# A change to a kernel

A Trainium2 kernel in raw Bass. Each change is traced through the code before it is run; then its result is given, and at the end why.

## The inputs

From the reference program:

~~~python
kernel_name = 'mk_lm_tower_d1_tok_ids512_r4_6a2ec4'
~~~

The reference program's inputs, by name, type and shape:

~~~text
x: int32 [8, 256]
L0_tok_W: float32 [128, 50257]
L0_tok_b: float32 [128]
L0_attn_Lambda_re: float32 [64]
L0_attn_Lambda_im: float32 [64]
L0_attn_B: float32 [64, 128, 2]
L0_attn_C: float32 [128, 64, 2]
L0_attn_D: float32 [128]
L0_attn_log_step: float32 [64, 1]
L0_ffn_router_w: float32 [8, 128]
L0_ffn_router_b: float32 [8]
L0_ffn_fc1_w: float32 [8, 512, 128]
L0_ffn_fc1_b: float32 [8, 512]
L0_ffn_fc2_w: float32 [8, 128, 256]
L0_ffn_fc2_b: float32 [8, 128]
~~~

## The kernel

This version passes the check below. Parts that the changes do not touch are left out, as marked.

~~~python
from contextlib import ExitStack
import numpy as np
import concourse.bass as bass
from concourse import mybir
F32 = mybir.dt.float32
BF16 = mybir.dt.bfloat16
I32 = mybir.dt.int32
U32 = mybir.dt.uint32
ALU = mybir.AluOpType
ACT = mybir.ActivationFunctionType
AX = mybir.AxisListType
P = 128
D = 128
SEQ = 256
NT = 16
GT = 4
NG = NT // GT
GW = GT * P
TOKENS = NT * P
NE = 8
XE = NE + 1
K = 2
HID = 256
W1 = 2 * HID + 4
WE = W1 + 2 * D
# ... lines 26 to 30 left out
EPS = 1e-5
# ... lines 32 to 34 left out
PI = 3.141592653589793
ROOT_GUESS = float(0x5F3759DF)
ROOT_SERIES = [-63 / 256, 35 / 128, -5 / 16, 3 / 8, -1 / 2, 1.0]
NR = len(ROOT_SERIES)
TWO_PI_1 = 6.28125
TWO_PI_2 = 2028.0 / 2 ** 20
# ... lines 41 to 47 stand in the diff
EARLY = FULL[1]
# ... lines 49 to 55 stand in the diff
    return i % 2 if i >= MIXED else 0
def bank_user(i):
    earlier = [t for t in range(i) if sides(t) == sides(i)]
    return earlier[-1] if earlier else None
def lm_tower(nc, tok, emb_table, emb_b, pos, prm_in, b_mat, c_mat, router_w, router_b, w_all, b2, out):
    with ExitStack() as ctx:
        def sb(name, shape, dt=F32):
            return ctx.enter_context(nc.sbuf_tensor(name, shape, dt))
        def bank(name, shape=(P, 512), dt=F32):
            return ctx.enter_context(nc.psum_tensor(name, list(shape), dt))
        def sem(name):
            return ctx.enter_context(nc.semaphore(name))
# ... lines 68 to 70 left out
        prm = sb("prm", [P, NPRM])
# ... lines 72 to 75 left out
        rw_sb = sb("rw_sb", [P, NE])
        rb_row = sb("rb_row", [1, NE])
        one_row = sb("one_row", [1, P])
# ... lines 79 to 84 left out
        ident = sb("ident", [P, P])
        ones_b = sb("ones_b", [P, P], BF16)
        before = sb("before", [P, P], BF16)
        upto = sb("upto", [P, P], BF16)
        ktab = sb("ktab", [P, SEQ + 1])
# ... lines 90 to 105 left out
        decay = sb("decay", [P, GW])
        btmp = sb("btmp", [P, 2, D])
        bbar = sb("bbar", [P, 2, D])
        bbarT = sb("bbarT", [P, 2, P])
# ... lines 110 to 129 stand in the diff
        arg8 = sb("arg8", [P, GT, 8], U32)
        pick = sb("pick", [P, K, GT, NE], BF16)
        picks = sb("picks", [P, NE])
        ptmp = sb("ptmp", [P, K, GT, NE])
# ... lines 134 to 142 left out
        done = sb("done", [XE, 1])
# ... lines 144 to 148 left out
        row_t = sb("row_t", [1, LONGEST])
# ... lines 150 to 155 left out
        warm = sb("warm", [1, 2])
# ... lines 157 to 159 left out
        w1b = [sb(f"w1b{j}", [P, W1]) for j in range(4)]
        xT = [sb(f"xT{j}", [P, P]) for j in range(2)]
        sil = [sb(f"sil{j}", [P, HID]) for j in range(2)]
        act_h = [sb(f"act_h{j}", [P, HID]) for j in range(2)]
        ysb = [sb(f"ysb{i}", [P, D]) for i in range(NTILES)]
        yres = sb("yres", [P, K, NT, D])
        ysum = sb("ysum", [P, GW])
# ... lines 167 to 182 stand in the diff
        s_dve = sem("s_dve"); s_act = sem("s_act")
        s_gath = [sem(f"s_gath{g}") for g in range(NG)]
# ... lines 185 to 193 stand in the diff
        s_tab = sem("s_tab"); s_table = sem("s_table"); s_done = sem("s_done"); s_pads = sem("s_pads")
        s_dup = sem("s_dup"); s_repeat = sem("s_repeat"); s_dest = sem("s_dest"); s_rowt = sem("s_rowt")
        s_xt = [sem(f"s_xt{i}") for i in range(NTILES)]
# ... lines 197 to 203 stand in the diff
        def group_rows(dram, first):
            return dram[first:first + GW, :].rearrange("(p j) d -> p j d", j=GT)
        @block.sync
        def _(sp):
            sp.dma_start(tok_sb[:, :], tok).then_inc(s_tok, 16)
            sp.dma_start(prm[:, :], prm_in).then_inc(s_prm, 16)
            sp.dma_start(bm[:, :, :], b_mat).then_inc(s_bc, 16)
            sp.dma_start(cm[:, :, :], c_mat).then_inc(s_bc, 16)
            sp.dma_start(rw_sb[:, :], router_w).then_inc(s_rw, 16)
            sp.dma_start(rb_row[:, :], router_b).then_inc(s_rw, 16)
            sp.dma_start(bias_f[:, :], b2).then_inc(s_b2, 16)
            sp.wait_ge(s_const, 3)
            sp.dma_start(sorted_rows[:, :].rearrange("(e q) d -> q e d", e=NE)[0:P, :, :],
                         pad[:, None, :].to_broadcast([P, NE, ROW])).then_inc(s_pads, 16)
            sp.wait_ge(s_gath[NG - 1], 16 * GT)
# ... lines 219 to 231 left out
            for part, (lo, hi) in enumerate(SPAN):
                sp.wait_ge(s_table, 2 * part + 2)
# ... lines 234 to 249 left out
        def _(pool):
# ... lines 251 to 322 left out
            def scatter_result(i):
# ... lines 324 to 329 left out
                gp.indirect_dma_start(results[:, :], bass.IndirectOffsetOnAxis(ap=target, axis=0),
                                      ysb[i][:, :], None, bounds_check=bound, oob_is_err=False
                                      ).then_inc(s_ys, 16)
# ... lines 333 to 340 left out
        def _(dve):
            v = nc.vector
            n = [0]
            def begin(ins):
                ins.then_inc(s_dve, 1)
                n[0] += 1
                return n[0]
            def settle():
                dve.wait_ge(s_dve, n[0])
            def until(mark):
                dve.wait_ge(s_dve, mark)
            def step(ins):
                begin(ins)
                settle()
            def C(i):
                return col[:, i:i + 1]
# ... lines 357 to 363 stand in the diff
                begin(v.tensor_scalar(C(PW).bitcast(I32), C(NN), 127.0, 8388608.0, ALU.add, ALU.mult))
                step(v.scalar_tensor_tensor(C(FF), C(NN), -LN2_HI, src, ALU.mult, ALU.add))
                step(v.scalar_tensor_tensor(C(FF), C(NN), -LN2_LO, C(FF), ALU.mult, ALU.add))
                step(v.tensor_tensor_scan(horner[:, :], C(FF).to_broadcast([P, NH]), taylor, EXP_TAYLOR[0],
# ... lines 368 to 390 left out
            v.scalar_tensor_tensor(cfrac[:, :], frac[:, :], -1.0, frac[:, :], ALU.mult, ALU.max).then_inc(s_frac, 1)
            def positions_bias():
# ... lines 393 to 427 stand in the diff
                def stats_of(j):
                    begin(v.bn_stats(stats[:, j, :], res[:, j, :]))
# ... lines 430 to 452 left out
                begin(v.tensor_tensor(C(Q1), C(R1), BOT, ALU.mult))
# ... lines 454 to 461 stand in the diff
                                               ALU.mult, ALU.add))
# ... lines 463 to 482 left out
                i = begin(v.tensor_tensor(w, a, var, ALU.mult))
                until(x)
# ... lines 485 to 502 stand in the diff
                v.scalar_tensor_tensor(bbar[:, 1, :], bm[:, 1, :], C(CA), btmp[:, 1, :],
                                       ALU.mult, ALU.subtract).then_inc(s_bbar, 1)
            def in_time(ap):
                return ap.rearrange("p (b q j) -> p b q j", b=2, j=GT)
            def by_tile(ap):
                return ap.rearrange("p (j b q) -> p b q j", j=GT, b=2)
            def both(ap):
# ... lines 510 to 516 stand in the diff
                v.tensor_tensor(in_time(rot[:, 1, :]), by_tile(ps_vs[:, :]), sin_b, ALU.mult).then_inc(s_rotin, 1)
# ... lines 518 to 545 stand in the diff
                for j in range(GT):
                    begin(v.max_index(arg8[:, j, :], top8[:, j, :], logit[:, j, :]))
                settle()
# ... lines 549 to 554 left out
                v.tensor_tensor(rows[:, 0, q, D + 1:ROW], top8[:, :, 0:1], top8[:, :, 1:2], ALU.subtract).then_inc(s_diff, 1)
                v.tensor_tensor(rows[:, 1, q, D + 1:ROW], top8[:, :, 1:2], top8[:, :, 0:1], ALU.subtract).then_inc(s_diff, 1)
                dve.wait_ge(s_pick, g + 1)
                step(v.tensor_reduce(picks[:, :], pick[:, :, :, :].rearrange("p k j e -> p e k j"), AX.XY, ALU.add))
                v.tensor_tensor(seen[:, g + 1, :], seen[:, g, :], picks[:, :], ALU.add).then_inc(s_seen, 1)
# ... lines 560 to 566 stand in the diff
                    v.tensor_reduce(slot[:, :, GT * g:GT * g + GT], ptmp[:, :, :, :], AX.X, ALU.add).then_inc(s_slot, 1)
                dve.wait_ge(s_slot, g + 1)
                dve.wait_ge(s_seen, g + 1)
            start_a, end_a = ends_a[:, 0:1], ends_a[:, 1:2]
            full_a, base_a, cut_a, take_a = (tab_a[:, i:i + 1] for i in range(4))
            def early_counts(part):
# ... lines 573 to 575 left out
                dve.wait_ge(s_cnt, part + 1)
# ... lines 577 to 580 left out
                dve.wait_ge(s_tiles, part + 1)
            def early_owners(part):
                n_t = SPAN[part][1] - SPAN[part][0]
                early_t = iota_t[0:NE, 0:n_t]
                dve.wait_ge(s_begin, part + 1)
# ... lines 586 to 594 left out
                v.tensor_tensor(done[0:NE, :], take_a, cut_a, ALU.subtract).then_inc(s_owner, 1)
                dve.wait_ge(s_owner, part + 1)
            def early_table(part):
                lo, hi = SPAN[part]
                dve.wait_ge(s_tab, part + 1)
                v.tensor_tensor(tile_ri[:, lo:hi], ps_tab[0:1, at_row:at_row + hi - lo], row_t[:, 0:hi - lo],
                                ALU.add).then_inc(s_table, 1)
                v.tensor_copy(tile_wi[:, lo:hi], ps_tab[0:1, at_weight:at_weight + hi - lo]).then_inc(s_table, 1)
# ... lines 603 to 605 left out
            def late_counts():
                begin(v.memset(last, float(P)))
                begin(v.memset(count, float(NTILES * P)))
                begin(v.scalar_tensor_tensor(regdone, done[:, :], -float(P), region_e[:, :], ALU.mult, ALU.add))
                settle()
                dve.wait_ge(s_cnt, 3)
                step(v.tensor_copy(tab[0:NE, 0:1], ps_tab[0:NE, 0:1]))
                step(v.tensor_tensor(tab[0:NE, 1:2], tab[0:NE, 0:1], region_e[0:NE, :], ALU.subtract))
                begin(v.tensor_scalar(last, last, float(P), None, ALU.subtract))
                step(v.tensor_scalar(tiles, count, P / 2 - 0.5, 1.0 / P, ALU.add, ALU.mult))
                step(v.tensor_scalar(tiles, tiles, MAGIC, None, ALU.add))
                v.scalar_tensor_tensor(tiles_b[:, :], tiles, MAGIC, done[:, :],
                                       ALU.subtract, ALU.add).then_inc(s_tiles, 1)
                dve.wait_ge(s_tiles, 3)
            def late_owners():
                dve.wait_ge(s_begin, 3)
                step(v.tensor_copy(ends[:, :], ps_tab[0:XE, 1:3]))
                begin(v.tensor_scalar(begun[:, :], late_t, start, None, ALU.is_ge))
                begin(v.scalar_tensor_tensor(rowbase, start, -float(P), regdone, ALU.mult, ALU.add))
                settle()
                begin(v.scalar_tensor_tensor(owner[:, :], late_t, end, begun[:, :], ALU.is_lt, ALU.mult))
                begin(v.tensor_scalar(rowval[:, :], late_t, float(P), rowbase, ALU.mult, ALU.add))
                settle()
                begin(v.scalar_tensor_tensor(rowcut[:, :], rowval[:, :], last, owner[:, :], ALU.min, ALU.mult))
                v.scalar_tensor_tensor(rowdup[:, :], rowval[:, :], last, owner[:, :],
                                       ALU.subtract, ALU.mult).then_inc(s_owner, 1)
                settle()
                dve.wait_ge(s_owner, 3)
            def late_table():
                dve.wait_ge(s_tab, 3)
                dve.wait_ge(s_dup, 1)
                v.tensor_copy(tile_ri[:, EARLY:NTILES], ps_tab[0:1, at_row:at_row + LATE]).then_inc(s_table, 1)
                v.tensor_copy(tile_wi[:, EARLY:NTILES], ps_tab[0:1, at_weight:at_weight + LATE]).then_inc(s_table, 1)
                v.tensor_scalar(repeat[:, :], ps_tab[:, at_dup:at_dup + LATE], iota_p[:, :], float(SKIP),
                                ALU.is_gt, ALU.mult).then_inc(s_repeat, 1)
            def expert_weights(i):
                at = dve.value_load(tile_wi[0:1, i:i + 1], min_val=0, max_val=(NE - 1) * WE)
                if i >= 4:
                    dve.wait_ge(s_a, 2 * i - 6)
                v.tensor_copy(w1b[i % 4][:, :], w_sb[:, bass.ds(at, W1)]).then_inc(s_wb, 1)
            def gated(i):
                for c in range(2):
                    if c == 0:
                        dve.wait_ge(s_wb, i + 1)
                        dve.wait_ge(s_lin, i + 1)
                        if i >= 2:
# ... lines 652 to 658 stand in the diff
                if i not in CHUNKS:
                    return
                c = CHUNKS.index(i)
# ... lines 662 to 667 left out
                v.tensor_scalar(gate_w[:, q], gate_t[:, q], 0.5, 0.5, ALU.mult, ALU.add).then_inc(s_gw, 1)
# ... lines 669 to 699 stand in the diff
                        dve.wait_ge(s_table, 4)
                    if i + 2 == FULL[1]:
                        dve.wait_ge(s_table, 6)
                    expert_weights(i + 2)
# ... lines 704 to 719 stand in the diff
                q = slice(GT * g, GT * g + GT)
# ... lines 721 to 727 left out
        def _(act):
# ... lines 729 to 733 left out
            a.activation(sinw[:, :], sfrac[:, :], ACT.Sin, scale=2 * PI).then_inc(s_trig, 1)
            act.wait_ge(s_frac, 2)
            a.activation(cosw[:, :], cfrac[:, :], ACT.Sin, bias=prm[:, 6:7], scale=-2 * PI).then_inc(s_trig, 1)
            act.wait_ge(s_bc, 32)
            a.activation(cmat[:, 0, :], cm[:, 0, :], ACT.Identity, scale=prm[:, NPRM - 1:NPRM]).then_inc(s_cmat, 1)
            a.activation(cmat[:, 1, :], cm[:, 1, :], ACT.Identity, scale=-2.0).then_inc(s_cmat, 1)
# ... lines 740 to 751 stand in the diff
                if g >= 2:
                    act.wait_ge(s_y, 2 * g - 2)
                a.copy(uT[:, g % 2, :], ps_uT[:, :]).then_inc(s_uT, 1)
# ... lines 755 to 781 stand in the diff
                a.copy(rows[:, 1, q, 0:D], rows[:, 0, q, 0:D]).then_inc(s_rows, 1)
            normed_u(0); copy_uT(0)
            act.wait_ge(s_bbarTp, 1)
            a.copy(bbarT[:, :, :].rearrange("p c s -> p (c s)"), ps_bT).then_inc(s_bbarT, 1)
            act.wait_ge(s_radius, 1)
            a.activation(decay[:, :].rearrange("p (b t) -> p b t", b=2),
                         ktab[:, None, 0:SEQ].to_broadcast([P, 2, SEQ]), ACT.Identity,
                         bias=col[:, 31:32], scale=0.0).then_inc(s_decay, 1)
# ... lines 790 to 806 stand in the diff
                    act.wait_ge(s_lin, i - 1)
                a.copy(xT[i % 2][:, :], ps_t[:, 0:P]).then_inc(s_te, 1)
            def gate(i):
                act.wait_ge(s_gate, i + 1)
                act.wait_ge(s_wb, i + 1)
                if i >= 2:
                    act.wait_ge(s_a, 2 * i - 2)
                for c in range(2):
                    q = slice(c * P, (c + 1) * P)
                    a.activation(sil[i % 2][:, q], ps_g[i % 2][:, q], ACT.Silu,
                                 bias=w1b[i % 4][:, 2 * HID + c:2 * HID + c + 1]).then_inc(s_sil, 1)
            def router_gates(c):
# ... lines 819 to 821 left out
                a.activation(gate_t[:, q], xt[:, q, D + 1], ACT.Tanh, scale=0.5).then_inc(s_gt, 1)
            def keep(i):
                act.wait_ge(s_op, i + 1)
                act.wait_ge(s_gw, chunk_of(i) + 1)
                a.activation(ysb[i][:, :], ps_o[sides(i)][:, 0:D], ACT.Identity, scale=gate_w[:, i:i + 1]).then_inc(s_oe, 1)
            turn_copy(0)
            turn_copy(1)
            for i in range(NTILES):
                gate(i)
                if i in CHUNKS:
# ... lines 832 to 844 stand in the diff
                act.dma_start(yres[:, 1, GT * g:GT * g + GT, :], group_rows(results, TOKENS + g * GW)).then_inc(s_yl[g], 16)
            for g in range(1, NG, 2):
                act.wait_ge(s_fin, g + 1)
                act.dma_start(group_rows(out_rows, g * GW), res[:, GT * g:GT * g + GT, :]).then_inc(s_out, 16)
        @block.tensor
        def _(pe):
            te = nc.tensor
            def turn_u(g):
                if g >= 1:
                    pe.wait_ge(s_uT, g)
                for j in range(GT):
                    pe.wait_ge(s_un, GT * g + j + 1)
                    ins = te.transpose(ps_uT[:, j * P:(j + 1) * P], un[:, j, :], ident[:, :])
                ins.then_inc(s_uTp, 1)
            def b_times_u(g):
                pe.wait_ge(s_uT, g + 1)
                if g == 0:
                    pe.wait_ge(s_bbarT, 1)
                else:
                    pe.wait_ge(s_rotin, g)
                te.matmul(ps_v[:, :], bbarT[:, 0, :], uT[:, g % 2, :], start=True, stop=True).then_inc(s_bu, 1)
                te.matmul(ps_vs[:, :], bbarT[:, 1, :], uT[:, g % 2, :], start=True, stop=True).then_inc(s_bu, 1)
            def outputs(g, h):
                if g == 0:
                    pe.wait_ge(s_cmat, 3)
                else:
                    pe.wait_ge(s_gel, 2 * g)
# ... lines 872 to 925 stand in the diff
            turn_u(0)
# ... lines 927 to 949 stand in the diff
                    pe.wait_ge(s_const, 1)
                pe.wait_ge(s_seen, part + 2)
                te.matmul(ps_tab[0:NE, 0:1], seen[:, part + 2, :], ones_b[:, 0:1], start=True, stop=True).then_inc(s_cnt, 1)
            def find_ends(part):
                n_e, n_tiles = (XE, tiles_b) if part == 2 else (NE, tiles_a)
                pe.wait_ge(s_tiles, part + 1)
                te.matmul(ps_tab[0:n_e, 1:2], before[0:n_e, 0:n_e], n_tiles[:, :], start=True, stop=True)
                te.matmul(ps_tab[0:n_e, 2:3], upto[0:n_e, 0:n_e], n_tiles[:, :],
                          start=True, stop=True).then_inc(s_begin, 1)
            def list_tiles(part):
                n_t = SPAN[part][1] - SPAN[part][0]
                pe.wait_ge(s_owner, part + 1)
                if part < 2:
                    te.matmul(ps_tab[0:1, at_row:at_row + n_t], base_a, owner_a[:, 0:n_t], start=True, stop=True)
                    te.matmul(ps_tab[0:1, at_weight:at_weight + n_t], weight_e[0:NE, :], owner_a[:, 0:n_t],
                              start=True, stop=True).then_inc(s_tab, 1)
                else:
                    te.matmul(ps_tab[0:1, at_row:at_row + n_t], one_e[:, :], rowcut[:, :], start=True, stop=True)
                    te.matmul(ps_tab[0:1, at_weight:at_weight + n_t], weight_e[:, :], owner[:, :],
                              start=True, stop=True).then_inc(s_tab, 1)
# ... lines 970 to 991 stand in the diff
            def first(i):
# ... lines 993 to 996 left out
                if i == 0:
                    pe.wait_ge(s_rotin, NG)
                for c in range(2):
# ... lines 1000 to 1013 stand in the diff
                at = pe.value_load(tile_wi[0:1, i:i + 1], min_val=0, max_val=(NE - 1) * WE)
                if bank_user(i) is None:
                    pe.wait_ge(s_gel, 2 * NG)
                    if i > 0:
                        pe.wait_ge(s_slot, NG)
                else:
                    pe.wait_ge(s_oe, bank_user(i) + 1)
                for c in range(2):
                    pe.wait_ge(s_a, 2 * i + c + 1)
# ... lines 1023 to 1026 left out
            pe.wait_ge(s_table, 2)
            pe.wait_ge(s_w, 16 * NE)
            pe.wait_ge(s_bias, 48)
            pe.wait_ge(s_ones3, 1)
# ... lines 1031 to 1041 stand in the diff
                    list_tiles(1)
                if i == FULL[0]:
                    pe.wait_ge(s_table, 4)
                if i == FULL[1]:
# ... lines 1046 to 1058 stand in the diff
    i = np.arange(D)
    exponent = np.where(i % 2 == 0, i, i + 1).astype(np.float32) / np.float32(D)
    angle = (at / np.power(np.float32(10000.0), exponent)).astype(np.float32)
    table = np.where(i % 2 == 0, np.cos(angle), np.sin(angle)).astype(np.float32)
# ... lines 1063 to 1069 stand in the diff
    import concourse.bacc as bacc
    from concourse.bass_utils import run_bass_kernel_spmd
    x = {k: np.asarray(v) for k, v in inputs.items()}
# ... lines 1073 to 1101 left out
~~~

## The check

Each version is built for the chip and then run in the instruction-level simulator with its race detector on. The run must end, and the outputs must be finite and agree with the reference within bounds. A version can fail by a data race, a semaphore race, a deadlock, NaN or inf, wrong values, a read of memory that it has not written, or a refusal by the build. The simulator fills memory that was never written with NaN and refuses most reads of bytes that still belong to an earlier tile.

## Change 1, to the kernel above

~~~diff
--- before.py
+++ after.py
@@ -41,7 +41,9 @@
 TWO_PI_3 = 2 * PI - TWO_PI_1 - TWO_PI_2
 EXP_TAYLOR = [1 / 5040, 1 / 720, 1 / 120, 1 / 24, 1 / 6, 1 / 2, 1.0, 1.0]
 NH = len(EXP_TAYLOR) - 1
-NPRM = 8 + NH + GT * NR
+NORMS = [(0, 0), (0, 1), (1, 0), (0, 2), (1, 1), (0, 3), (1, 2), (1, 3)]
+NORM_DONE = {n: 2 * c for n, c in zip(NORMS, [1, 2, 3, 4, 4, 5, 6, 7])}
+NPRM = 8 + NH + 2 * GT * NR
 AHEAD = 3
 FULL = [g * GT * K - (NE - 1) for g in (2, 3)]
 SPAN = [(0, FULL[0]), (FULL[0], FULL[1]), (FULL[1], NTILES)]
@@ -49,7 +51,7 @@
 LATE = NTILES - EARLY
 LONGEST = max(b - a for a, b in SPAN)
 CHUNKS = [0, 2, 4, FULL[0], 13, EARLY, 21, 25, 29, 33, 36, NTILES]
-MIXED = 8
+MIXED = 4
 def chunk_of(i):
     return max(c for c in range(len(CHUNKS) - 1) if CHUNKS[c] <= i)
 def sides(i):
@@ -110,20 +112,20 @@
         cmat = sb("cmat", [P, 2, D])
         diag = sb("diag", [P, P])
         res = sb("res", [P, NT, D])
-        stats = sb("stats", [P, GT, 6])
-        mv = sb("mv", [P, 2, 2, GT, 2])
-        rstd = sb("rstd", [P, 2, 2, GT])
-        root = sb("root", [P, 5, GT])
-        root_h = sb("root_h", [P, GT, NR])
-        root_p = sb("root_p", [P, GT, NR])
-        nmr = sb("nmr", [P, 2, 2, GT])
+        stats = sb("stats", [P, 2 * GT, 6])
+        mv = sb("mv", [P, len(NORMS) * GT, 2])
+        rstd = sb("rstd", [P, len(NORMS) * GT])
+        root = sb("root", [P, 5, 2 * GT])
+        root_h = sb("root_h", [P, 2 * GT, NR])
+        root_p = sb("root_p", [P, 2 * GT, NR])
+        nmr = sb("nmr", [P, len(NORMS) * GT])
         un = sb("un", [P, GT, D])
         uT = sb("uT", [P, 2, GW])
         rot = sb("rot", [P, 2, GW])
         zin = sb("zin", [P, GW])
         zst = sb("zst", [P, GW])
-        zrot = sb("zrot", [P, 2, GW])
-        gel = sb("gel", [P, GW])
+        zrot = sb("zrot", [P, 2, 2, GW])
+        gel = sb("gel", [P, 2, GW])
         rows = sb("rows", [P, K, NT, ROW])
         xnT = sb("xnT", [P, GW])
         top8 = sb("top8", [P, GT, 8])
@@ -167,16 +169,16 @@
         banks = [bank(f"bank{i}") for i in range(8)]
         ps_uT, ps_v, ps_vs = banks[0:3]
         ps_y = banks[3:5]
-        ps_xT = banks[5:7]
-        ps_lg = banks[7][:, 0:GT * NE]
-        ps_pos = banks[7][:, GT * NE:2 * GT * NE]
+        ps_xT = banks[5]
+        ps_lg = [banks[7 - g % 2][:, 0:GT * NE] for g in range(NG)]
+        ps_pos = [banks[7 - g % 2][:, GT * NE:2 * GT * NE] for g in range(NG)]
         ps_bT = banks[7][:, 2 * GT * NE:2 * GT * NE + 2 * P]
         ps_tab = banks[0]
         at_row, at_weight, at_dup = 8, 48, 128
-        ps_t = banks[6]
+        ps_t = banks[5]
         ps_g = banks[1:3]
-        ps_l = [banks[3], banks[5]]
-        ps_o = [banks[4], banks[7]]
+        ps_l = [banks[3], banks[7]]
+        ps_o = [banks[4], banks[6]]
         s_tok = sem("s_tok"); s_prm = sem("s_prm"); s_pos_in = sem("s_pos_in"); s_bc = sem("s_bc")
         s_rw = sem("s_rw"); s_b2 = sem("s_b2"); s_w = sem("s_w");
         s_ktab = sem("s_ktab"); s_rooth = sem("s_rooth"); s_ones3 = sem("s_ones3"); s_ident = sem("s_ident"); s_pool = sem("s_pool"); s_const = sem("s_const")
@@ -185,9 +187,9 @@
         s_frac = sem("s_frac"); s_trig = sem("s_trig"); s_radius = sem("s_radius"); s_decay = sem("s_decay")
         s_bbar = sem("s_bbar"); s_bbarTp = sem("s_bbarTp"); s_bbarT = sem("s_bbarT"); s_cmat = sem("s_cmat")
         s_split = sem("s_split"); s_biasp = sem("s_biasp"); s_bias = sem("s_bias")
-        s_n1 = sem("s_n1"); s_un = sem("s_un"); s_uTp = sem("s_uTp"); s_uT = sem("s_uT")
+        s_norm = sem("s_norm"); s_un = sem("s_un"); s_uTp = sem("s_uTp"); s_uT = sem("s_uT")
         s_bu = sem("s_bu"); s_rotin = sem("s_rotin"); s_zrot = sem("s_zrot"); s_y = sem("s_y")
-        s_gel = sem("s_gel"); s_n2 = sem("s_n2"); s_xn = sem("s_xn"); s_rows = sem("s_rows")
+        s_gel = sem("s_gel"); s_xn = sem("s_xn"); s_rows = sem("s_rows")
         s_xTp = sem("s_xTp"); s_xnT = sem("s_xnT"); s_lg = sem("s_lg"); s_pick = sem("s_pick")
         s_seen = sem("s_seen"); s_pos = sem("s_pos"); s_diff = sem("s_diff"); s_slot = sem("s_slot"); s_scat = [sem(f"s_scat{g}") for g in range(NG)]
         s_cnt = sem("s_cnt"); s_tiles = sem("s_tiles"); s_begin = sem("s_begin"); s_owner = sem("s_owner")
@@ -197,7 +199,7 @@
         s_tp = sem("s_tp"); s_te = sem("s_te"); s_wb = sem("s_wb"); s_gate = sem("s_gate"); s_lin = sem("s_lin")
         s_sil = sem("s_sil"); s_a = sem("s_a"); s_op = sem("s_op"); s_oe = sem("s_oe")
         s_gt = sem("s_gt"); s_gw = sem("s_gw")
-        s_ys = sem("s_ys")
+        s_ys = sem("s_ys"); s_warm = sem("s_warm")
         s_yl = [sem(f"s_yl{g}") for g in range(NG)]; s_fin = sem("s_fin"); s_out = sem("s_out")
         block = ctx.enter_context(nc.Block())
         out_rows = out.rearrange("b s d -> (b s) d")
@@ -357,7 +359,7 @@
             (STEP, RM, TH, KT, TU, HI, LO, T0, T1, R1, I1, P1, Q1, DEN, NRE, NIM, CA, CB, NN, FF, PW) = range(21)
             LR, LI, LS, DV, TOP, BOT, HALF_PI = (prm[:, i:i + 1] for i in range(7))
             taylor = prm[:, 7:7 + NH]
-            series = prm[:, 7 + NH:7 + NH + GT * NR]
+            series = prm[:, 7 + NH:7 + NH + 2 * GT * NR]
             def exp_col(dst, src):
                 step(v.tensor_scalar(C(NN), src, 1.4426950408889634, MAGIC, ALU.mult, ALU.add))
                 step(v.tensor_scalar(C(NN), C(NN), MAGIC, -126.0, ALU.subtract, ALU.max))
@@ -393,35 +395,34 @@
                 dve.wait_ge(s_pos_in, 48)
                 step(v.tensor_tensor(pos_sb[:, :, :], pos_sb[:, :, :],
                                      embb_sb[:, None, :].to_broadcast([P, GT, D]), ALU.add))
-            def scalars(which, g, done):
-                st = mv[:, which, g % 2]
-                for j in range(GT):
-                    begin(v.bn_aggr(st[:, j, :], stats[:, j, :]))
-                settle()
-                var, y, a, my, w = (root[:, i, :] for i in range(5))
-                begin(v.tensor_scalar(var, st[:, :, 1], EPS, None, ALU.add))
-                settle()
+            def norm(*which):
+                at = NORMS.index(which[0]) * GT
+                n_c = GT * len(which)
+                q = slice(at, at + n_c)
+                for j in range(n_c):
+                    begin(v.bn_aggr(mv[:, at + j, :], stats[:, j, :]))
+                settle()
+                var, y, a, my, w = (root[:, i, 0:n_c] for i in range(5))
+                step(v.tensor_scalar(var, mv[:, q, 1], EPS, None, ALU.add))
                 step(v.tensor_scalar(y.bitcast(I32), var.bitcast(I32), -0.5, ROOT_GUESS, ALU.mult, ALU.add))
                 begin(v.tensor_tensor(a, y, y, ALU.mult))
-                begin(v.scalar_tensor_tensor(my, st[:, :, 0], -1.0, y, ALU.mult, ALU.mult))
+                begin(v.scalar_tensor_tensor(my, mv[:, q, 0], -1.0, y, ALU.mult, ALU.mult))
                 settle()
                 step(v.tensor_tensor(w, a, var, ALU.mult))
-                step(v.tensor_scalar(root_h[:, :, 1:NR], w[:, :, None].to_broadcast([P, GT, NR - 1]), -1.0, None, ALU.add))
-                step(v.tensor_tensor_scan(root_p[:, :, :].rearrange("p j k -> p (j k)"),
-                                          root_h[:, :, :].rearrange("p j k -> p (j k)"), series, 0.0,
+                step(v.tensor_scalar(root_h[:, 0:n_c, 1:NR], w[:, :, None].to_broadcast([P, n_c, NR - 1]), -1.0, None, ALU.add))
+                step(v.tensor_tensor_scan(root_p[:, 0:n_c, :].rearrange("p j k -> p (j k)"),
+                                          root_h[:, 0:n_c, :].rearrange("p j k -> p (j k)"), series[:, 0:n_c * NR], 0.0,
                                           ALU.mult, ALU.add))
-                v.tensor_tensor(rstd[:, which, g % 2, :], root_p[:, :, NR - 1], y, ALU.mult).then_inc(done, 1)
-                v.tensor_tensor(nmr[:, which, g % 2, :], root_p[:, :, NR - 1], my, ALU.mult).then_inc(done, 1)
-            def embed(g):
+                v.tensor_tensor(rstd[:, q], root_p[:, 0:n_c, NR - 1], y, ALU.mult).then_inc(s_norm, 1)
+                v.tensor_tensor(nmr[:, q], root_p[:, 0:n_c, NR - 1], my, ALU.mult).then_inc(s_norm, 1)
+                dve.wait_ge(s_norm, NORM_DONE[which[-1]])
+            def embed_sums(g, at=0):
                 dve.wait_ge(s_gath[g], 16 * GT)
                 e = res[:, GT * g:GT * g + GT, :]
                 step(v.tensor_tensor(e, e, pos_sb[:, :, :], ALU.add))
                 for j in range(GT):
-                    begin(v.bn_stats(stats[:, j, :], res[:, GT * g + j, :]))
-                settle()
-                if g >= 2:
-                    dve.wait_ge(s_un, GT * (g - 1))
-                scalars(0, g, s_n1)
+                    begin(v.bn_stats(stats[:, at + j, :], res[:, GT * g + j, :]))
+                settle()
             def embed_and_radius():
                 dve.wait_ge(s_gath[0], 16 * GT)
                 e = res[:, 0:GT, :]
@@ -454,8 +455,8 @@
                 until(x)
                 begin(v.scalar_tensor_tensor(C(FF), C(NN), -LN2_LO, C(FF), ALU.mult, ALU.add))
                 settle()
-                st = mv[:, 0, 0]
-                var, y, a, my, w = (root[:, i, :] for i in range(5))
+                st = mv[:, 0:GT, :]
+                var, y, a, my, w = (root[:, i, 0:GT] for i in range(5))
                 for j in range(GT):
                     i = begin(v.bn_aggr(st[:, j, :], stats[:, j, :]))
                 x = begin(v.tensor_tensor_scan(horner[:, :], C(FF).to_broadcast([P, NH]), taylor, EXP_TAYLOR[0],
@@ -485,18 +486,18 @@
                 begin(v.scalar_tensor_tensor(C(CA), C(NRE), C(P1), C(T0), ALU.mult, ALU.add))
                 x = begin(v.scalar_tensor_tensor(C(CB), C(NRE), C(Q1), C(T1), ALU.mult, ALU.subtract))
                 until(i)
-                i = begin(v.tensor_scalar(root_h[:, :, 1:NR], w[:, :, None].to_broadcast([P, GT, NR - 1]), -1.0, None, ALU.add))
+                i = begin(v.tensor_scalar(root_h[:, 0:GT, 1:NR], w[:, :, None].to_broadcast([P, GT, NR - 1]), -1.0, None, ALU.add))
                 until(x)
                 dve.wait_ge(s_bc, 32)
                 begin(v.tensor_scalar(btmp[:, 0, :], bm[:, 1, :], C(CB), None, ALU.mult))
                 until(i)
-                i = begin(v.tensor_tensor_scan(root_p[:, :, :].rearrange("p j k -> p (j k)"),
-                                               root_h[:, :, :].rearrange("p j k -> p (j k)"), series, 0.0,
+                i = begin(v.tensor_tensor_scan(root_p[:, 0:GT, :].rearrange("p j k -> p (j k)"),
+                                               root_h[:, 0:GT, :].rearrange("p j k -> p (j k)"), series[:, 0:GT * NR], 0.0,
                                                ALU.mult, ALU.add))
                 x = begin(v.tensor_scalar(btmp[:, 1, :], bm[:, 0, :], C(CB), None, ALU.mult))
                 until(i)
-                v.tensor_tensor(rstd[:, 0, 0, :], root_p[:, :, NR - 1], y, ALU.mult).then_inc(s_n1, 1)
-                v.tensor_tensor(nmr[:, 0, 0, :], root_p[:, :, NR - 1], my, ALU.mult).then_inc(s_n1, 1)
+                v.tensor_tensor(rstd[:, 0:GT], root_p[:, 0:GT, NR - 1], y, ALU.mult).then_inc(s_norm, 1)
+                v.tensor_tensor(nmr[:, 0:GT], root_p[:, 0:GT, NR - 1], my, ALU.mult).then_inc(s_norm, 1)
                 until(x)
                 v.scalar_tensor_tensor(bbar[:, 0, :], bm[:, 0, :], C(CA), btmp[:, 0, :],
                                        ALU.mult, ALU.add).then_inc(s_bbar, 1)
@@ -510,7 +511,7 @@
                 return ap.rearrange("p (q j) -> p q j", j=GT)[:, None, :, :].to_broadcast([P, 2, SEQ // GT, GT])
             cos_b = both(cosw[:, 0:SEQ])
             sin_b = both(sinw[:, 0:SEQ])
-            def scan(g):
+            def scan_in(g):
                 dve.wait_ge(s_bu, 2 * g + 1)
                 begin(v.tensor_tensor(in_time(rot[:, 0, :]), by_tile(ps_v[:, :]), cos_b, ALU.mult))
                 dve.wait_ge(s_bu, 2 * g + 2)
@@ -518,28 +519,28 @@
                 settle()
                 dve.wait_ge(s_rotin, g + 1)
                 step(v.tensor_tensor(zin[:, :], rot[:, 0, :], rot[:, 1, :], ALU.add))
+            def scan_out(g):
                 if g == 0:
                     dve.wait_ge(s_decay, 2)
+                else:
+                    dve.wait_ge(s_zrot, 2 * g)
                 step(v.tensor_tensor_scan(zst[:, :], decay[:, :], zin[:, :], 0.0, ALU.mult, ALU.add))
-                if g >= 1:
-                    dve.wait_ge(s_y, 2 * g)
-                v.tensor_tensor(by_tile(zrot[:, 0, :]), in_time(zst[:, :]), cos_b, ALU.mult).then_inc(s_zrot, 1)
-                v.tensor_tensor(by_tile(zrot[:, 1, :]), in_time(zst[:, :]), sin_b, ALU.mult).then_inc(s_zrot, 1)
-            def add_gelu(g):
+                if g >= 2:
+                    dve.wait_ge(s_y, 2 * g - 2)
+                v.tensor_tensor(by_tile(zrot[:, g % 2, 0, :]), in_time(zst[:, :]), cos_b, ALU.mult).then_inc(s_zrot, 1)
+                v.tensor_tensor(by_tile(zrot[:, g % 2, 1, :]), in_time(zst[:, :]), sin_b, ALU.mult).then_inc(s_zrot, 1)
+            def gelu_sums(g, at=0):
                 for h in range(2):
                     dve.wait_ge(s_gel, 2 * g + h + 1)
                     t = GT * g + 2 * h
                     e = res[:, t:t + 2, :].rearrange("p j d -> p (j d)")
-                    step(v.tensor_tensor(e, e, gel[:, h * SEQ:(h + 1) * SEQ], ALU.add))
+                    step(v.tensor_tensor(e, e, gel[:, g % 2, h * SEQ:(h + 1) * SEQ], ALU.add))
                     for j in range(2 * h, 2 * h + 2):
-                        begin(v.bn_stats(stats[:, j, :], res[:, GT * g + j, :]))
-                settle()
-                if g >= 2:
-                    dve.wait_ge(s_xn, GT * (g - 1))
-                scalars(1, g, s_n2)
+                        begin(v.bn_stats(stats[:, at + j, :], res[:, GT * g + j, :]))
+                settle()
             def choose(g):
                 dve.wait_ge(s_lg, g + 1)
-                logit = ps_lg.rearrange("p (j e) -> p j e", e=NE)
+                logit = ps_lg[g].rearrange("p (j e) -> p j e", e=NE)
                 for j in range(GT):
                     begin(v.max(top8[:, j, :], logit[:, j, :]))
                 settle()
@@ -560,7 +561,7 @@
             def find_slots(g):
                 dve.wait_ge(s_pos, g + 1)
                 step(v.tensor_tensor(ptmp[:, :, :, :],
-                                     ps_pos[:, None, :].to_broadcast([P, K, GT * NE])
+                                     ps_pos[g][:, None, :].to_broadcast([P, K, GT * NE])
                                      .rearrange("p k (j e) -> p k j e", e=NE),
                                      pick[:, :, :, :], ALU.mult))
                 with nc.allow_low_precision(reason="row numbers are exact integers"):
@@ -652,7 +653,7 @@
                             dve.wait_ge(s_op, i - 1)
                     dve.wait_ge(s_sil, 2 * i + c + 1)
                     q = slice(c * P, (c + 1) * P)
-                    v.scalar_tensor_tensor(act_h[i % 2][:, q], ps_l[sides(i)][:, q],
+                    v.scalar_tensor_tensor(act_h[i % 2][:, q], ps_l[i % 2][:, q],
                                            w1b[i % 4][:, 2 * HID + 2 + c:2 * HID + 3 + c],
                                            sil[i % 2][:, q], ALU.add, ALU.mult).then_inc(s_a, 1)
             def weigh(i):
@@ -669,31 +670,44 @@
             positions_bias()
             dve.wait_ge(s_rooth, 1)
             embed_and_radius()
-            embed(1)
-            scan(0)
-            embed(2)
-            add_gelu(0)
-            scan(1)
+            embed_sums(1)
+            norm((0, 1))
+            scan_in(0)
+            scan_out(0)
+            scan_in(1)
+            scan_out(1)
+            gelu_sums(0)
+            norm((1, 0))
+            embed_sums(2)
+            gelu_sums(1, GT)
+            norm((0, 2), (1, 1))
             choose(0)
-            embed(3)
+            embed_sums(3)
             find_slots(0)
-            add_gelu(1)
-            scan(2)
+            norm((0, 3))
             choose(1)
+            scan_in(2)
             find_slots(1)
+            scan_out(2)
             early_counts(0)
-            add_gelu(2)
+            scan_in(3)
+            scan_out(3)
             early_owners(0)
-            scan(3)
+            gelu_sums(2)
+            norm((1, 2))
             early_table(0)
-            choose(2)
+            gelu_sums(3)
+            norm((1, 3))
             dve.wait_ge(s_table, 2)
             dve.wait_ge(s_w, 16 * NE)
             expert_weights(0)
+            choose(2)
             expert_weights(1)
             find_slots(2)
             early_counts(1)
-            add_gelu(3)
+            choose(3)
+            early_owners(1)
+            find_slots(3)
             for i in range(NTILES):
                 if i + 2 < NTILES:
                     if i + 2 == FULL[0]:
@@ -704,16 +718,11 @@
                 gated(i)
                 weigh(i)
                 if i == 0:
-                    early_owners(1)
+                    early_table(1)
+                    late_counts()
                 if i == 1:
-                    early_table(1)
-                    choose(3)
+                    late_owners()
                 if i == 2:
-                    find_slots(3)
-                    late_counts()
-                if i == 3:
-                    late_owners()
-                if i == 4:
                     late_table()
             for g in range(NG):
                 dve.wait_ge(s_yl[g], 32)
@@ -740,12 +749,13 @@
             act.wait_ge(s_ident, 1)
             a.activation(diag[:, :], ident[:, :], ACT.Identity, scale=prm[:, 3:4]).then_inc(s_cmat, 1)
             def normed_u(g):
-                act.wait_ge(s_n1, 2 * g + 2)
+                act.wait_ge(s_norm, NORM_DONE[0, g])
+                c = NORMS.index((0, g)) * GT
                 for j in range(GT):
                     if g >= 1:
                         act.wait_ge(s_uTp, g)
                     a.activation(un[:, j, :], res[:, GT * g + j, :], ACT.Identity,
-                                 bias=nmr[:, 0, g % 2, j:j + 1], scale=rstd[:, 0, g % 2, j:j + 1]
+                                 bias=nmr[:, c + j:c + j + 1], scale=rstd[:, c + j:c + j + 1]
                                  ).then_inc(s_un, 1)
             def copy_uT(g):
                 act.wait_ge(s_uTp, g + 1)
@@ -755,27 +765,22 @@
             def gelu(g):
                 for h in range(2):
                     act.wait_ge(s_y, 2 * g + h + 1)
-                    if g >= 1:
-                        act.wait_ge(s_n2, 2 * g)
-                    a.activation(gel[:, h * SEQ:(h + 1) * SEQ], ps_y[h][:, 0:SEQ], ACT.Gelu_apprx_tanh
+                    if g >= 2:
+                        act.wait_ge(s_norm, NORM_DONE[1, g - 2])
+                    a.activation(gel[:, g % 2, h * SEQ:(h + 1) * SEQ], ps_y[h][:, 0:SEQ], ACT.Gelu_apprx_tanh
                                  ).then_inc(s_gel, 1)
             def normed_x(g):
-                act.wait_ge(s_n2, 2 * g + 2)
+                act.wait_ge(s_norm, NORM_DONE[1, g])
+                c = NORMS.index((1, g)) * GT
                 for j in range(GT):
                     a.activation(rows[:, 0, GT * g + j, 0:D], res[:, GT * g + j, :], ACT.Identity,
-                                 bias=nmr[:, 1, g % 2, j:j + 1], scale=rstd[:, 1, g % 2, j:j + 1]
+                                 bias=nmr[:, c + j:c + j + 1], scale=rstd[:, c + j:c + j + 1]
                                  ).then_inc(s_xn, 1)
             def copy_xnT(g):
-                if g == NG - 1:
-                    act.wait_ge(s_xTp, 2 * g + 2)
+                act.wait_ge(s_xTp, g + 1)
+                if g >= 1:
                     act.wait_ge(s_lg, g)
-                    a.copy(xnT[:, :], ps_xT[0][:, :]).then_inc(s_xnT, 2)
-                    return
-                for h in range(2):
-                    act.wait_ge(s_xTp, 2 * g + h + 1)
-                    if g >= 1:
-                        act.wait_ge(s_lg, g)
-                    a.copy(xnT[:, h * SEQ:(h + 1) * SEQ], ps_xT[h][:, 0:SEQ]).then_inc(s_xnT, 1)
+                a.copy(xnT[:, :], ps_xT[:, :]).then_inc(s_xnT, 1)
             def second_rows(g):
                 act.wait_ge(s_xn, GT * g + GT)
                 q = slice(GT * g, GT * g + GT)
@@ -790,17 +795,20 @@
             act.wait_ge(s_decay, 1)
             a.activation(decay[:, SEQ:SEQ + 1], ktab[:, 0:1], ACT.Identity, scale=0.0).then_inc(s_decay, 1)
             normed_u(1); copy_uT(1)
+            a.activation(warm[:, 0:1], ktab[0:1, 0:1], ACT.Gelu_apprx_tanh).then_inc(s_warm, 1)
             gelu(0)
-            normed_u(2); copy_uT(2)
+            gelu(1)
             normed_x(0); copy_xnT(0); second_rows(0)
-            gelu(1)
+            normed_x(1)
+            normed_u(2)
+            copy_xnT(1); copy_uT(2); second_rows(1)
             normed_u(3); copy_uT(3)
-            normed_x(1); copy_xnT(1); second_rows(1)
             gelu(2)
+            gelu(3)
             normed_x(2); copy_xnT(2); second_rows(2)
-            gelu(3)
-            act.wait_ge(s_rowt, 1)
-            a.activation(warm[:, :], row_t[:, 0:2], ACT.Silu)
+            act.wait_ge(s_warm, 1)
+            a.activation(warm[:, 1:2], ktab[0:1, 1:2], ACT.Silu)
+            normed_x(3); copy_xnT(3); second_rows(3)
             def turn_copy(i):
                 act.wait_ge(s_tp, i + 1)
                 if i >= 2:
@@ -832,13 +840,8 @@
                     router_gates(CHUNKS.index(i))
                 if i + 2 < NTILES:
                     turn_copy(i + 2)
-                if i == 0:
-                    normed_x(3)
-                    copy_xnT(3)
                 if i >= 1:
                     keep(i - 1)
-                if i == 1:
-                    second_rows(3)
             keep(NTILES - 1)
             act.wait_ge(s_ys, 16 * NTILES)
             for g in range(NG):
@@ -872,54 +875,43 @@
                 pe.wait_ge(s_zrot, 2 * g + 2)
                 for j in range(2 * h, 2 * h + 2):
                     q = ps_y[h][:, (j % 2) * P:(j % 2 + 1) * P]
-                    te.matmul(q, zrot[:, 0, j * P:(j + 1) * P], cmat[:, 0, :], start=True, stop=False)
-                    te.matmul(q, zrot[:, 1, j * P:(j + 1) * P], cmat[:, 1, :], start=False, stop=False)
+                    te.matmul(q, zrot[:, g % 2, 0, j * P:(j + 1) * P], cmat[:, 0, :], start=True, stop=False)
+                    te.matmul(q, zrot[:, g % 2, 1, j * P:(j + 1) * P], cmat[:, 1, :], start=False, stop=False)
                     ins = te.matmul(q, uT[:, g % 2, j * P:(j + 1) * P], diag[:, :], start=False, stop=True)
                 ins.then_inc(s_y, 1)
-            def turn_last_x():
-                g = NG - 1
-                pe.wait_ge(s_xnT, 2 * g)
+            def turn_x(g):
+                if g >= 1:
+                    pe.wait_ge(s_xnT, g)
                 for j in range(GT):
                     pe.wait_ge(s_xn, GT * g + j + 1)
-                    ins = te.transpose(ps_xT[0][:, j * P:(j + 1) * P], rows[:, 0, GT * g + j, 0:D], ident[:, :])
-                ins.then_inc(s_xTp, 2)
-            def turn_x(g):
-                for h in range(2):
-                    if g >= 1:
-                        pe.wait_ge(s_xnT, 2 * g)
-                    for j in range(2):
-                        pe.wait_ge(s_xn, GT * g + 2 * h + j + 1)
-                        ins = te.transpose(ps_xT[h][:, j * P:(j + 1) * P], rows[:, 0, GT * g + 2 * h + j, 0:D],
-                                           ident[:, :])
-                    ins.then_inc(s_xTp, 1)
+                    ins = te.transpose(ps_xT[:, j * P:(j + 1) * P], rows[:, 0, GT * g + j, 0:D], ident[:, :])
+                ins.then_inc(s_xTp, 1)
             def logits(g):
                 if g == 0:
                     pe.wait_ge(s_rw, 32)
                     pe.wait_ge(s_const, 1)
-                else:
-                    pe.wait_ge(s_slot, g)
-                    pe.wait_ge(s_diff, 2 * g)
-                te.matmul(ps_lg, one_row[:, :], rb_row[:, None, :].to_broadcast([1, GT, NE]), start=True, stop=False)
+                if g >= 2:
+                    pe.wait_ge(s_slot, g - 1)
+                te.matmul(ps_lg[g], one_row[:, :], rb_row[:, None, :].to_broadcast([1, GT, NE]), start=True, stop=False)
+                pe.wait_ge(s_xnT, g + 1)
                 for j in range(GT):
-                    pe.wait_ge(s_xnT, 2 * g + j // 2 + 1)
-                    ins = te.matmul(ps_lg[:, j * NE:(j + 1) * NE], xnT[:, j * P:(j + 1) * P], rw_sb[:, :],
+                    ins = te.matmul(ps_lg[g][:, j * NE:(j + 1) * NE], xnT[:, j * P:(j + 1) * P], rw_sb[:, :],
                                     start=False, stop=(j == GT - 1))
                 ins.then_inc(s_lg, 1)
             def positions(g):
                 pe.wait_ge(s_pick, g + 1)
                 if g >= 1:
-                    pe.wait_ge(s_slot, g)
                     pe.wait_ge(s_seen, g)
                 else:
                     pe.wait_ge(s_const, 1)
-                te.matmul(ps_pos, ones_b[:, :],
+                te.matmul(ps_pos[g], ones_b[:, :],
                           seen[:, g:g + 1, :].to_broadcast([P, GT, NE]), start=True, stop=False)
                 for k in range(K):
                     for j in range(GT - 1):
-                        te.matmul(ps_pos[:, (j + 1) * NE:GT * NE], ones_b[:, :],
+                        te.matmul(ps_pos[g][:, (j + 1) * NE:GT * NE], ones_b[:, :],
                                   pick[:, k, j:j + 1, :].to_broadcast([P, GT - 1 - j, NE]), start=False, stop=False)
                 for k in range(K):
-                    ins = te.matmul(ps_pos, before[:, :], pick[:, k, :, :].rearrange("p j e -> p (j e)"),
+                    ins = te.matmul(ps_pos[g], before[:, :], pick[:, k, :, :].rearrange("p j e -> p (j e)"),
                                     start=False, stop=(k == K - 1))
                 ins.then_inc(s_pos, 1)
             pe.wait_ge(s_ident, 1)
@@ -927,23 +919,6 @@
             pe.wait_ge(s_bbar, 2)
             te.transpose(ps_bT[:, 0:P], bbar[:, 0, :], ident[:, :])
             te.transpose(ps_bT[:, P:2 * P], bbar[:, 1, :], ident[:, :]).then_inc(s_bbarTp, 1)
-            b_times_u(0)
-            turn_u(1)
-            outputs(0, 0)
-            outputs(0, 1)
-            b_times_u(1)
-            turn_u(2)
-            turn_x(0)
-            logits(0)
-            outputs(1, 0)
-            positions(0)
-            outputs(1, 1)
-            b_times_u(2)
-            turn_u(3)
-            turn_x(1)
-            logits(1)
-            outputs(2, 0)
-            positions(1)
             def count_rows(part):
                 if part == 0:
                     pe.wait_ge(s_uT, NG)
@@ -970,22 +945,41 @@
                     te.matmul(ps_tab[:, at_dup:at_dup + n_t], ones_e[:, :], rowdup[:, :],
                               start=True, stop=True).then_inc(s_dup, 1)
             base_a = tab_a[:, 1:2]
+            b_times_u(0)
+            turn_u(1)
+            b_times_u(1)
+            outputs(0, 0)
+            outputs(0, 1)
+            outputs(1, 0)
+            outputs(1, 1)
+            turn_x(0)
+            logits(0)
+            turn_x(1)
+            positions(0)
+            turn_u(2)
+            logits(1)
+            b_times_u(2)
+            positions(1)
+            turn_u(3)
+            b_times_u(3)
             count_rows(0)
+            outputs(2, 0)
+            find_ends(0)
             outputs(2, 1)
-            b_times_u(3)
-            find_ends(0)
+            outputs(3, 0)
+            outputs(3, 1)
             turn_x(2)
+            list_tiles(0)
             logits(2)
-            list_tiles(0)
-            outputs(3, 0)
+            turn_x(3)
             positions(2)
+            logits(3)
             count_rows(1)
-            outputs(3, 1)
             find_ends(1)
             def turn(i):
                 pe.wait_ge(s_xt[i], 16)
                 if i == 0:
-                    pe.wait_ge(s_xnT, 2 * NG - 2)
+                    pe.wait_ge(s_xnT, NG)
                 else:
                     pe.wait_ge(s_te, i)
                 te.transpose(ps_t[:, 0:P], xt[:, i, 0:D], ident[:, :]).then_inc(s_tp, 1)
@@ -1000,14 +994,14 @@
                     ins = te.matmul(ps_g[i % 2][:, c * P:(c + 1) * P], w1b[i % 4][:, c * P:(c + 1) * P],
                                     xT[i % 2][:, :], start=True, stop=True)
                 ins.then_inc(s_gate, 1)
-                if bank_user(i) is None:
+                if i == 0:
                     pe.wait_ge(s_gel, 2 * NG - 1)
-                    if i > 0:
-                        pe.wait_ge(s_xnT, 2 * NG)
+                elif i == 1:
+                    pe.wait_ge(s_slot, NG - 1)
                 else:
-                    pe.wait_ge(s_a, 2 * bank_user(i) + 2)
+                    pe.wait_ge(s_a, 2 * i - 2)
                 for c in range(2):
-                    ins = te.matmul(ps_l[sides(i)][:, c * P:(c + 1) * P], w1b[i % 4][:, (2 + c) * P:(3 + c) * P],
+                    ins = te.matmul(ps_l[i % 2][:, c * P:(c + 1) * P], w1b[i % 4][:, (2 + c) * P:(3 + c) * P],
                                     xT[i % 2][:, :], start=True, stop=True)
                 ins.then_inc(s_lin, 1)
             def second(i):
@@ -1031,11 +1025,11 @@
             turn(0)
             turn(1)
             first(0)
+            positions(3)
+            count_rows(2)
             for i in range(NTILES):
                 if i + 2 < NTILES:
                     turn(i + 2)
-                if i == 0:
-                    turn_last_x()
                 if i + 1 < NTILES:
                     first(i + 1)
                 if i == 0:
@@ -1046,13 +1040,8 @@
                     pe.wait_ge(s_table, 6)
                 second(i)
                 if i == 0:
-                    logits(3)
+                    find_ends(2)
                 if i == 1:
-                    positions(3)
-                    count_rows(2)
-                if i == 2:
-                    find_ends(2)
-                if i == 3:
                     list_tiles(2)
 def positions_table():
     at = np.arange(1, SEQ + 1, dtype=np.float32)[:, None]
@@ -1063,7 +1052,7 @@
     return np.ascontiguousarray(table.reshape(P // 2, GT, D))
 def constant_columns():
     top = np.repeat(np.array([1.0, 0.0], np.float32), P // 2)
-    fixed = [np.float32(PI / 2)] + [np.float32(c) for c in EXP_TAYLOR[1:] + ROOT_SERIES * GT]
+    fixed = [np.float32(PI / 2)] + [np.float32(c) for c in EXP_TAYLOR[1:] + ROOT_SERIES * (2 * GT)]
     return np.concatenate([top[:, None], 1 - top[:, None], np.tile(np.array(fixed, np.float32), (P, 1)),
                            4 * top[:, None] - 2], axis=1)
 def kernel(**inputs):
~~~

### Trace

1. Hunks in order.
   - Constants: `NORMS`, `NORM_DONE`, `NPRM` with 2*GT*NR series columns; `MIXED` goes 8 to 4.
   - Buffers: stats, mv, rstd, root*, nmr resized; `zrot` and `gel` doubled.
   - PSUM: `ps_xT` and `ps_t` on bank 5; `ps_lg`/`ps_pos` alternate between banks 7 and 6; `ps_l` is banks 3 and 7; `ps_o` is banks 4 and 6.
   - Semaphores: `s_norm` replaces `s_n1`/`s_n2`; `s_warm` is new.
   - DVE: `norm`, `embed_sums`, `scan_in`/`scan_out`, `gelu_sums`, new order; `early_owners(1)`, `choose(3)`, `find_slots(3)` move ahead of the tile loop.
   - ACT: new order, one `copy_xnT`, second warm read from `ktab`.
   - PE: `turn_x`, `logits`, `positions` indexed, new order; `count_rows(2)` moves ahead of the loop, `find_ends(2)` to i=0, `list_tiles(2)` to i=1.
   - Host: `ROOT_SERIES * (2 * GT)`.

2. Parameter columns. NH=7, NR=6, GT=4: NPRM = 8+7+48 = 63. The seven named columns, seven Taylor columns, 48 series and one final column also make 63, so `prm[:, NPRM - 1:NPRM]` still names `4 * top - 2`. `series[:, 0:n_c * NR]` takes 24 or 48 columns, equal to the flattened `root_h`. Column 0 of `root_h` restarts the scan; its initialisation is left out.

3. Does `NORM_DONE` match the calls? DVE runs the embed_and_radius pair (2), (0,1) 4, (1,0) 6, the joint (0,2),(1,1) 8, (0,3) 10, (1,2) 12, (1,3) 14. The zip gives 2,4,6,8,8,10,12,14 in NORMS order. In the joint call, at=12 and n_c=8; stats 0..3 come from `embed_sums(2)`, 4..7 from `gelu_sums(1, GT)`, and (1,1) starts at 16. These agree.

4. Buffer reuse. `zrot[:, g % 2]` is rewritten for g=2 after `s_y` >= 2, meaning both outputs(0) halves, and for g=3 after 4. `zst` is rewritten after `s_zrot` >= 2g. `gel` at g=2 waits for 6, g=3 for 8, after the `gelu_sums` reads. `uT` at g=2 waits `s_y` >= 2. Could gelu_sums(1) overwrite `res` while normed_u(1) reads it? gelu(1) follows normed_u(1) on ACT's strict FIFO, and `s_gel` gates DVE.

5. Prologue progress.
   - DVE's choose(0) needs turn_x(0) and logits(0); ACT has run gelu(0), gelu(1), normed_x(0) by then.
   - find_slots(0) needs positions(0), which PE issues after turn_x(1); normed_x(1) needs s_norm 8, already past.
   - norm (0,3) then frees normed_u(3). copy_xnT(1) precedes copy_uT(2), matching logits(1) before b_times_u(2).
   - count_rows(0) waits `s_uT` 4: turn_u(3) follows positions(1), and copy_uT(3) needs s_y 4, from outputs(1). It proceeds.
   - early_table(0) needs list_tiles(0), after turn_x(2), whose normed_x(2) needs s_norm 12, issued before early_table(0).
   - Pool's own order is left out; no printed wait forms a cycle.

6. Does find_slots(3) before gated(0) lock up? positions(3) follows first(0) on PE. first(0) needs turn(0), `s_wb` 1 and `s_gel` 7, none of which needs gated(0). In the loop early_table(1) waits for list_tiles(1), which follows first(1) and needs only expert weights and `s_slot` 3. late_owners at i=1 waits find_ends(2), after second(0); late_table at i=2 waits list_tiles(2), after second(1). Each is reachable.

7. Banks 3 to 7. first(0) writes bank 3 after `s_gel` 7; second(0) writes bank 4 after 8. first(1) writes bank 7 after `s_slot` 3, so group 2's reads there are done. Later `s_a` >= 2*i-2 covers gated(i-2). With MIXED=4, sides(5)=1 is the first on bank 6; `bank_user(5)` is None, so it waits `s_slot` 4. bank_user(6)=4 and bank_user(7)=5 wait `s_oe`. turn(0) enters bank 5 after `s_xnT` 4. logits(2) and logits(3) wait for the slot reads two groups back. positions(g) writes the logit bank after `s_pick`, which follows max and max_index.

8. Warm. The two one-element writes are disjoint and ordered by `s_warm`; `ktab` was already read whole for `decay`. Legal and written.

9. Bank 0, `ps_tab`. Which wait orders the moved `count_rows(2)` with DVE's table work? Its only applicable wait is `pe.wait_ge(s_seen, part + 2)`, i.e. 4; the `s_uT` wait belongs to part 0. `s_seen` 4 is raised by the last line of choose(3). DVE then runs `early_owners(1)` and only after that find_slots(3).

   early_owners(1) waits `s_begin` 2, raised by find_ends(1) well before turn(0), and takes its region starts and ends from `ps_tab[0:NE, 1:3]`. That read is in left-out lines 586 to 594; the printed pieces showing it are the `s_begin` wait, `start_a, end_a = ends_a[...]`, and late_owners' twin `v.tensor_copy(ends[:, :], ps_tab[0:XE, 1:3])`.

   PE meanwhile goes first(0), positions(3), count_rows(2), which writes `ps_tab[0:NE, 0:1]`. positions(3) needs `s_pick` 4 and `s_seen` 3, both met before choose(3) ends. So when `s_seen` reaches 4, the PE write and the DVE read are both released with nothing between them.

10. Before the change, list_tiles(1), with its wait for `s_owner` 2, came ahead of count_rows(2) on PE, and early_owners(1) and early_table(1) came ahead of choose(3) on DVE. Both orders are gone: list_tiles(1) now stands after count_rows(2), and choose(3) ahead of early_owners(1). Are disjoint columns enough? Column 0 and columns 1:3 do not share bytes, but both lie on partitions 0..7 of bank 0. The Trainium skill's PSUM page says a TensorE write and a VectorE read of one bank and quadrant collide even on disjoint columns, and must be guarded by bank × quadrant.

11. Other bank 0 pairs: count_rows(1) waits `s_seen` 3, and choose(2) follows early_table(0) and its `s_table` wait; find_ends(2) waits `s_tiles` 3, after early_table(1); list_tiles(1) waits `s_owner` 2; list_tiles(2) waits 3. Only the count_rows(2) pair is open. Its values would survive in a byte-exact model, since column 0 was consumed by early_counts(1).

12. Weighing: progress, norm counts and double buffers hold. The one fault found is the unordered PE write and DVE read in bank 0 at the end of choose(3). It should show as a PSUM bank conflict, unless the detector compares only bytes or the left-out read differs; in that case the version would pass.

Verdict before the run: it fails with a data race (chance of passing: 35 in 100).

### Result

The version failed with a data race.

~~~text
PsumBankConflict: PSUM bank conflict (core 0): PE WRITE(bank0) and the earlier DVE READ(bank0) both use PSUM bank 0, partitions 0-31, and nothing orders them: the earlier instruction is DVE instruction #297 and engine PE is only synchronized with DVE instructions through #296.
Prior Instruction I-1477 : DVE TensorCopy wait:S[s_begin]>=2 out=[dt.float32@ends_a_set:[[2, 8], [1, 2]]] in=[dt.float32@bank0_set+1:[[512, 8], [1, 2]]]  update:S[s_dve]++1
Current Instruction I-3281 :  PE Matmult wait:S[s_seen]>=4 out=[dt.float32@bank0_set:[[512, 8], [1, 1]]] in=[dt.bfloat16@ones_b_set:[[128, 128], [1, 1]], dt.bfloat16@seen_set+32:[[40, 128], [1, 8]]] start_tensor_calc=True stop_tensor_calc=True tile_size=(128, 32) tile_position=(0, 0)  update:S[s_cnt]++1
~~~

## Trying a fix

Step 9 found this: the message's PE Matmult waiting `s_seen` >= 4 is `count_rows(2)`, and DVE #297, waiting `s_begin` >= 2, is the `ends_a` copy in `early_owners(1)`. A repair can order that copy first; `s_owner` 2, raised at the end of `early_owners(1)`, does so and leaves the order of calls.

~~~diff
--- before.py
+++ after.py
@@ -925,4 +925,6 @@
                     pe.wait_ge(s_const, 1)
                 pe.wait_ge(s_seen, part + 2)
+                if part == 2:
+                    pe.wait_ge(s_owner, 2)
                 te.matmul(ps_tab[0:NE, 0:1], seen[:, part + 2, :], ones_b[:, 0:1], start=True, stop=True).then_inc(s_cnt, 1)
             def find_ends(part):
~~~

The wait puts the bank 0 read before the PE write. It adds no cycle: `early_owners(1)` needs only `find_ends(1)`, already issued, and `positions(3)` precedes the wait, so `find_slots(3)` can still follow. The third `s_owner` increment comes after `find_ends(2)`, hence after this wait. The other printed bank 0 pairs are guarded. What remains is a fault in Pool's left-out order or a later conflict that the stop hid. Chance of passing: 84 in 100.

The patched version passed the check.

The run confirms that waiting for `s_owner` 2 orders the matmul of `count_rows(2)` behind the bank 0 read and that the prologue still completes; the patched version was not run on a chip. The patch cures the fault and leaves the new order of calls as it stands. It gives up overlap between `count_rows(2)`, with the PE work queued behind it, and the later steps of `early_owners(1)`. No other printed place needs mending.

## Why change 1 failed

The rule, from the message and the PSUM page, is that a TensorE write and a VectorE read in one bank and 32-partition quadrant must be ordered. Before the change, `s_seen` 4 came after `early_owners(1)` and `early_table(1)` on DVE, so it implied that their reads were over. A chip would be exposed: the page reports `PSUM_COLLISION` and wrong data for overlapping accesses. Whether these two overlap there is not run.

The trace in hindsight. Steps 9 and 10 decided it, and they hold. Step 9 inferred the copy from left-out lines 586 to 594; the message confirms it as a DVE TensorCopy into `ends_a`. It also settles step 12's doubt whether the detector compares only bytes: it reports disjoint columns of a bank.

Step 6 is false where it says `list_tiles(1)` "needs only expert weights and `s_slot` 3": it also waits for `s_owner` 2, as step 11 says. The conclusion there that the order makes progress is unaffected, and the patched version ran to its end. Step 8 is false where it says `ktab` was "read whole" for `decay`: the printed reads there take columns 0 to `SEQ` - 1 of its `SEQ + 1`, which include the two columns that the warm steps read, so its conclusion stands. The trace named no second fault, and the run of the patched version showed none.

To carry over. When a PE write to a shared PSUM bank is moved, or the DVE or ACT steps around it are reordered, check that each DVE or ACT access to that bank and quadrant, other columns included, is ordered against the write: either the write waits, directly or through other waits, until the access is over, or the access waits for the write.
